# A change to a kernel

A Trainium2 kernel in raw Bass. Each change is traced through the code before it is run; then its result is given, and at the end why.

## The inputs

From the reference program:

~~~python
kernel_name = 'mk_hybrid_d1_jaxref_r8_fd46b3'
~~~

The reference program's inputs, by name, type and shape:

~~~text
L0_attn_a_X: float32 [1, 2048, 128]
L0_attn_a_Wq: float32 [4, 128, 128]
L0_attn_a_Wk: float32 [4, 128, 128]
L0_attn_a_Wv: float32 [4, 128, 128]
L0_attn_a_Wg: float32 [4, 128, 128]
L0_attn_a_Wo: float32 [4, 128, 128]
L0_attn_a_W1: float32 [4, 128, 256]
L0_attn_a_W2: float32 [4, 256, 128]
L0_attn_a_ln_scale: float32 [128]
L0_attn_a_ln_bias: float32 [128]
L0_attn_a_gn_scale: float32 [4, 128]
L0_attn_a_gn_bias: float32 [4, 128]
L0_attn_b_conv_w: float32 [128, 1, 4]
L0_attn_b_conv_b: float32 [128]
L0_attn_b_qk_w: float32 [256, 128]
L0_attn_b_v_w: float32 [256, 128]
L0_attn_b_g_w: float32 [256, 128]
L0_attn_b_g_b: float32 [256]
L0_attn_b_o_w: float32 [128, 256]
L0_attn_b_ln_g: float32 [128]
L0_attn_b_ln_b: float32 [128]
L0_attn_b_freqs: float32 [16, 16]
L0_attn_b_gamma: float32 [16, 1, 1]
L0_ffn_gate_w: float32 [8, 128]
L0_ffn_shared_gate: float32 [256, 128]
L0_ffn_shared_up: float32 [256, 128]
L0_ffn_shared_down: float32 [128, 256]
L0_ffn_r_gate: float32 [8, 256, 128]
L0_ffn_r_up: float32 [8, 256, 128]
L0_ffn_r_down: float32 [8, 128, 256]
~~~

## The kernel

This version passes the check below. Parts that the changes do not touch are left out, as marked.

~~~python
from contextlib import ExitStack
import numpy as np
import concourse.bass as bass
from concourse import mybir
ALU = mybir.AluOpType
ACT = mybir.ActivationFunctionType
AX = mybir.AxisListType
F32 = mybir.dt.float32
I32 = mybir.dt.int32
P = 128
T = 2048
NCH = T // P
D = 128
LAYERS, HEADS, DH, FA = 4, 8, 16, 256
QUARTER = HEADS // 2
GROUPS = NCH // 2
# ... lines 17 to 22 stand in the diff
STEP_SCALE = (3 / 8) ** 0.2
SEED_SCALE = -(STEP_SCALE / 2) ** (1 / 3)
SEED = float(0x5F3759DF) + float(np.log2(-SEED_SCALE)) * 2.0 ** 23 - 2.0 ** 31 + 30000.0
def routing_tables():
    earlier = (np.arange(P)[:, None] < np.arange(P)[None, :]).astype(np.float32)
    ones = np.ones((P, P), np.float32)
    rows = [EXPERTS - np.arange(EXPERTS), np.arange(TILES),
            (np.arange(EXPERTS * NCH) % NCH != 0)]
    return np.concatenate([earlier, ones] + [np.tile(r.astype(np.float32)[None], (P, 1)) for r in rows], 1)
def retention_tables():
    gam = (np.float32(1.0) - np.exp(np.linspace(np.log(1 / 32), np.log(1 / 64), HEADS))
           .astype(np.float32)).astype(np.float64)
    inv = (np.float32(1.0) / np.power(np.float32(10000.0), np.arange(0, DH, 2, dtype=np.float32)
                                      / np.float32(DH))).astype(np.float32)
    ang = (np.arange(T, dtype=np.float32)[:, None] * inv[None, :]).astype(np.float64)
    cos, sin = np.cos(ang), np.sin(ang)
    i = np.arange(T) % P
    up = gam[None, :] ** i[:, None]
    down = gam[None, :] ** (-i[:, None].astype(np.float64))
    ct = np.zeros((T, 2, HEADS, DH // 2, 2))
    st = np.zeros((T, 2, HEADS, DH // 2, 2))
# ... lines 44 to 47 left out
    rot = np.stack([ct.reshape(NCH, P, 256), st.reshape(NCH, P, 256)], 0)
    rot = np.ascontiguousarray(rot.transpose(2, 0, 1, 3)).astype(np.float32)
    head = np.arange(D) // DH
    hm = (head[:, None] % QUARTER == np.arange(QUARTER)[None, :]).astype(np.float32)
    block = (head[:, None] == head[None, :]).astype(np.float32)
    causal = (np.arange(P)[:, None] <= np.arange(P)[None, :]).astype(np.float32)
    dec = np.repeat((gam[head] ** P)[:, None], NCH, 1)
    dec[:, NCH - 1] = 0.0
    eye = np.eye(P, dtype=np.float32)
    small = np.concatenate([eye, causal, block, hm, dec, routing_tables()], 1).astype(np.float32)
    return rot, np.ascontiguousarray(small)
def wait(eng, sem, value):
    if isinstance(value, int) and value <= 0:
        return
    eng.wait_ge(sem, value)
def spread(ap, axis, n):
    shape = list(ap.shape)
    shape[axis] = n
    return ap.broadcast_to(shape)
def build(nc, a, outs):
    ctx = ExitStack()
    with ctx:
        def sb(name, shape, dt=F32):
            return ctx.enter_context(nc.sbuf_tensor(name, shape, dt))
        def sem(name):
            return ctx.enter_context(nc.semaphore(name))
        xin = sb("xin", [P, NCH, D])
        resid = sb("resid", [P, NCH, D])
        stats = sb("next_stats", [P, NCH, 6])
        small = sb("small", [P, 5 * P + QUARTER + NCH + EXPERTS + TILES + EXPERTS * NCH])
        eye, causal, block = small[:, 0:P], small[:, P:2 * P], small[:, 2 * P:3 * P]
        headmask = small[:, 3 * P:3 * P + QUARTER]
        decay = small[:, 3 * P + QUARTER:3 * P + QUARTER + NCH]
        banks = ctx.enter_context(nc.psum_tensor("banks", [P, 8, 512], F32))
        at = 3 * P + QUARTER + NCH
        route = {}
        for name, n in (("earlier", P), ("ones", P), ("rev", EXPERTS), ("tile_no", TILES),
                        ("restart", EXPERTS * NCH)):
            route[name] = small[:, at:at + n]
            at += n
        ffn_w = {
            "gate": sb("gate_sb", [P, EXPERTS]),
            "s_gu": sb("s_gu_sb", [P, 4, P]),
# ... lines 91 to 104 stand in the diff
              "o": sb("o_sb", [P, 2, D]), "g_b": sb("g_b_sb", [P, 2]), "conv_w": sb("conv_w_sb", [P, 4]),
              "conv_b": sb("conv_b_sb", [P, 1]), "ln_g": sb("ln_g_sb", [P, D]),
# ... lines 107 to 117 stand in the diff
    yield
    eng.wait_ge(chain, n)
    eng.tensor_tensor(tmp, y, y, ALU.mult).then_inc(chain, 1)
    yield
# ... lines 122 to 139 left out
    eng.scalar_tensor_tensor(out=out, in0=tmp, scalar=5 * STEP_SCALE ** 4, in1=y, op0=ALU.add,
                             op1=ALU.mult).then_inc(done, 1)
def rsqrt(*args):
    for _ in rsqrt_steps(*args):
# ... lines 144 to 150 stand in the diff
        def sb(name, shape, dt=F32):
            return ctx.enter_context(nc.sbuf_tensor(name, shape, dt))
        def sem(name):
            return ctx.enter_context(nc.semaphore(name))
# ... lines 155 to 162 left out
        stats = sb("stats", [P, 4, 6])
# ... lines 164 to 178 left out
        qk = sb("qk", [P, RING, 2, 2, D])
        qkT = sb("qkT", [P, RING, 2, 2, P])
        qexp = sb("qexp", [P, 2, 2, QUARTER, P])
        ve = sb("ve", [P, RING, 2, 4, 2, 2, DH])
        th = sb("th", [P, RING, 2, D])
        gate = sb("gate", [P, RING, 2, D])
        gs = sb("gs", [P, RING, 2, D])
        gb = sb("gb", [P, RING, 2, D])
# ... lines 187 to 189 left out
        yT = sb("yT", [P, 2, P])
        yc = sb("yc", [P, RING, 2, D])
        sq = sb("sq", [P, 2, D])
        gyT = sb("gyT", [P, 2, P])
# ... lines 194 to 205 stand in the diff
            "v_mean", "v_centred",
            "qkT_sb", "qexp_act", "att_raw", "yT_sb", "yc_sb", "sq_ready", "gyT_sb", "xzT_sb", "v_sb",
            "h_sb", "hT_sb",
            "rot_sum", "att_masked_rest", "gsb_ready",
# ... lines 210 to 215 left out
        def pair(t, g):
            p2 = (g & (GROUPS - 1)) * 2
            return t[:, bass.ds(p2, 2), :]
        def layer(g):
            return (g >> 3) & (LAYERS - 1)
        LAG = 7
        def run(step):
            def go(eng):
                for t in range(STEPS + LAG):
                    step(t, t % RING, lambda n: 0 <= t - n < STEPS)
            return go
        with nc.Block() as blk:
            @blk.sync
            def _(sp):
                x_by_chunk = a["X"].rearrange("b (c p) d -> p (b c) d", p=P)
                sp.dma_start(xin[:, 0:EARLY], x_by_chunk[:, 0:EARLY]).then_inc(s["loaded_early_x"], 16)
                sp.dma_start(small[:], a["small"]).then_inc(loaded_small, 16)
                for n, name in enumerate(("Wq", "Wk", "Wv", "Wg")):
                    sp.dma_start(wqkvg[:, 0, n, :], a[name][0]).then_inc(s["loaded_first"], 16)
                for at in range(EARLY, NCH, 4):
                    sp.dma_start(rot[:, :, at:at + 4], a["rot"][:, :, at:at + 4]).then_inc(s["loaded_w"], 16)
                for n, name in enumerate(("Wq", "Wk", "Wv", "Wg")):
                    sp.dma_start(wqkvg[:, 1:, n, :], a[name][1:].rearrange("l c d -> c l d")) \
                      .then_inc(s["loaded_w"], 16)
                sp.dma_start(wo[:], a["Wo"].rearrange("l c d -> c l d")).then_inc(s["loaded_w"], 16)
                sp.dma_start(w1[:], a["W1"].rearrange("l c f -> c l f")).then_inc(s["loaded_w"], 16)
                sp.dma_start(w2[:], a["W2"].rearrange("l (f c) d -> c l f d", c=P)).then_inc(s["loaded_w"], 16)
                sp.dma_start(ffn_w["gate"][:], a["gateT"]).then_inc(loaded_ffn, 16)
# ... lines 244 to 251 stand in the diff
                   .then_inc(s["loaded_first"], 16)
                act.dma_start(lnsb[:, 1:2], a["ln_bias"].rearrange("(c o) -> c o", o=1)) \
                   .then_inc(s["loaded_first"], 16)
                act.dma_start(xin[:, EARLY:], a["X"].rearrange("b (c p) d -> p (b c) d", p=P)[:, EARLY:]) \
                   .then_inc(loaded_x, 16)
                act.dma_start(rot[:, :, 0:EARLY], a["rot"][:, :, 0:EARLY]).then_inc(s["loaded_early_rot"], 16)
                for dst, name in ((gns, "gn_scale"), (gnb, "gn_bias")):
                    act.dma_start(dst[:], a[name].partition_broadcast(P)).then_inc(s["loaded_w"], 16)
                act.wait_ge(s["loaded_first"], 16 * N_FIRST)
                def raw_scores(g, c):
                    wait(act, s["y_ready"], 2 * g + c - 1)
                    wait(act, s["att_ready"], 2 * g + c + 1)
                    act.activation(att[:, c, HALF:HEADS], b_att[:, HALF:HEADS], ACT.Copy) \
                       .then_inc(s["att_raw"], 1)
                def step(t, u, on):
                    if on(4):
                        g, v = t - 4, (u - 4) % RING
                        wait(act, s["gyt_ready"], g - 3)
                        wait(act, s["ytok_ready"], g + 1)
                        act.activation(yc[:, v].rearrange("p a b -> p (a b)"), b_y[:, 0:256], ACT.Copy) \
                           .then_inc(s["yc_sb"], 1)
                    if on(2):
                        g, v = t - 2, (u - 2) % RING
                        wait(act, s["qkt_ready"], g + 1)
                        wait(act, s["y_ready"], 2 * g - 6)
                        act.activation(qkT[:, v].rearrange("p a b c -> p (a b c)"), b_t, ACT.Copy) \
                           .then_inc(s["qkT_sb"], 1)
                    if on(2):
                        g, v = t - 2, (u - 2) % RING
                        wait(act, s["qkT_sb"], g + 1)
                        wait(act, s["att_ready"], 2 * g - 2)
                        for hd in range(QUARTER):
                            ins = act.activation(qexp[:, v % 2, :, hd, :], qkT[:, v, 0], ACT.Copy,
                                                 scale=headmask[:, hd:hd + 1])
                        ins.then_inc(s["qexp_act"], 1)
                    if on(7):
# ... lines 288 to 290 left out
                        act.activation(hT[:].rearrange("p a b -> p (a b)"), b_t, ACT.Copy) \
# ... lines 292 to 304 left out
                    if on(3):
# ... lines 306 to 308 left out
                        act.activation(yT[:].rearrange("p a b -> p (a b)"), b_y[:, 0:256], ACT.Copy) \
                           .then_inc(s["yT_sb"], 1)
                    if on(5):
# ... lines 312 to 314 left out
                        act.activation(gyT[:].rearrange("p a b -> p (a b)"), b_xz[:, 0:256], ACT.Copy) \
                           .then_inc(s["gyT_sb"], 1)
                    if on(4):
                        g, v = t - 4, (u - 4) % RING
# ... lines 319 to 321 left out
                    if on(0):
# ... lines 323 to 326 left out
                        for c in range(2):
                            src = b_vg[:, 256 * c:256 * c + D].rearrange("p (q j d) -> p q j d", q=4, j=2)
                            dst = ve[:, v, c].rearrange("p q e j d -> p q (e j) d")[:, :, 0:4:3, :]
                            act.activation(dst, src, ACT.Copy)
# ... lines 331 to 339 left out
                           .then_inc(s["h_sb"], 1)
                run(step)(act)
            @blk.gpsimd
# ... lines 343 to 349 stand in the diff
                    pool.tensor_tensor(att[:, c, HALF:HEADS], att[:, c, HALF:HEADS],
# ... lines 351 to 356 stand in the diff
                        pool.wait_ge(s["loaded_w"], 16 * N_W)
                        pool.tensor_scalar(gns[:], gns[:], 0.5, None, ALU.mult).then_inc(s["halved"], 1)
                        pool.tensor_scalar(gnb[:], gnb[:], 0.5, None, ALU.mult).then_inc(s["halved"], 1)
                        pool.wait_ge(s["halved"], 2)
                    if on(2):
                        g, v = t - 2, (u - 2) % RING
                        wait(pool, s["gate_ready"], g + 1)
                        wait(pool, s["gy_ready"], g - 3)
                        for dst, tab in ((gs, gns), (gb, gnb)):
                            row = spread(tab[:, bass.ds(layer(g), 1), :], 1, 2)
                            ins = pool.tensor_tensor(dst[:, v], gate[:, v], row, ALU.mult)
                        ins.then_inc(s["gsb_ready"], 1)
                    if on(1):
                        g, v = t - 1, (u - 1) % RING
                        wait(pool, s["rot_ready"], g + 1)
                        wait(pool, s["kv_ready"], g - 3)
                        wait(pool, s["qkt_ready"], g - 3)
                        pool.tensor_tensor(qk[:, v].rearrange("p a b c -> p (a b c)"),
                                           cosq[:].rearrange("p a b -> p (a b)"),
                                           sinq[:].rearrange("p a b -> p (a b)"), ALU.add) \
                            .then_inc(s["rot_sum"], 1)
                    if on(2):
                        masked(t - 2, 0)
                run(step)(pool)
            @blk.tensor
            def _(pe):
                pe.wait_ge(s["loaded_first"], 16 * N_FIRST)
                pe.wait_ge(loaded_small, 16)
                pe.wait_ge(s["zeroed"], 2)
                def scores(g, v, c):
# ... lines 387 to 389 left out
                    for hh in range(2):
                        rows = slice(64 * hh, 64 * hh + 64)
                        ins = pe.matmul(b_att[:, 4 * hh:4 * hh + 4, :], qkT[rows, v, 1, c],
                                        qexp[rows, v % 2, c], start=True, stop=True)
# ... lines 394 to 410 left out
                def step(t, u, on):
                    w = (u - 3) % RING
                    if isinstance(t, int) and t == 5:
                        pe.wait_ge(s["loaded_w"], 16 * N_W)
# ... lines 415 to 424 left out
                    if on(7):
# ... lines 426 to 428 left out
                        for n in range(4):
                            ins = pe.transpose(b_t[:, n * P:n * P + P],
                                               h[:, n // 2, (n % 2) * P:(n % 2) * P + P], eye)
# ... lines 432 to 435 left out
                    if on(7):
# ... lines 437 to 443 left out
                        for c in range(2):
                            for f in range(2):
                                ins = pe.matmul(b_sum[:, c * P:c * P + P], hT[:, 2 * c + f],
                                                w2[:, bass.ds(layer(g), 1), f, :], start=(f == 0),
# ... lines 448 to 521 left out
            def _(dve):
# ... lines 523 to 539 left out
                def normalise_input(part, lo, hi):
                    dve.wait_ge(s["start_rs"], part + 1)
# ... lines 542 to 545 left out
                    dve.wait_ge(s["resid_init"], part + 1)
                def centre_values(part, lo, hi):
# ... lines 548 to 550 left out
                    dve.wait_ge(s["v_mean"], part + 1)
# ... lines 552 to 558 left out
                dve.wait_ge(s["loaded_early_x"], 16)
                input_statistics(0, 0, EARLY, 2)
                normalise_input(0, 0, EARLY)
                dve.wait_ge(s["zeroed"], 2)
                dve.wait_ge(s["loaded_first"], 16 * N_FIRST)
                centre_values(0, 0, 1)
                def masked(g, c):
                    wait(dve, s["y_ready"], 2 * g + c - 1)
                    wait(dve, s["att_ready"], 2 * g + c + 1)
                    dve.tensor_tensor(att[:, c, 0:HALF], b_att[:, 0:HALF],
                                      spread(causal.unsqueeze(1), 1, HALF), ALU.mult).then_inc(s["att_masked"], 1)
# ... lines 570 to 609 left out
                def step(t, u, on):
                    if isinstance(t, int) and t == 1:
                        dve.wait_ge(loaded_x, 16)
                        input_statistics(1, EARLY, NCH, 2 + 3 + RS_LINKS)
                        dve.wait_ge(loaded_small, 16)
                        dve.wait_ge(s["loaded_early_rot"], 16)
                    if isinstance(t, int) and t == EARLY // 2:
                        normalise_input(1, EARLY, NCH)
                        dve.wait_ge(s["loaded_w"], 16 * N_W)
# ... lines 619 to 640 left out
                    if on(6):
                        for c in range(2):
                            ins = dve.bn_stats(stats[:, 2 + c],
                                               resid[:, bass.ds(((t - 6) & 7) * 2 + c, 1), :])
# ... lines 645 to 652 left out
                    if hi > lo:
                        for n in range(lo, hi):
                            ins = dve.bn_aggr(mv[:, n], stats[:, n])
# ... lines 656 to 669 left out
                    if on(1):
                        next(newton)
                        gates(t - 1, (u - 1) % RING)
# ... lines 673 to 675 left out
                    if hi > lo:
                        wait(dve, s["xzt_ready"], t)
                        for n in range(lo, hi):
                            g = t if n < 2 else t - 6
                            ins = dve.tensor_scalar(xz[:, n], resid[:, bass.ds((g & 7) * 2 + n % 2, 1), :],
# ... lines 681 to 685 left out
                    if on(5):
                        g, yv = t - 5, yc[:, v5].rearrange("p c (a d) -> p (c a) d", d=DH)
                        dve.tensor_tensor(yv, yv, spread(rs[:, 4:20].unsqueeze(2), 2, DH), ALU.mult) \
# ... lines 689 to 705 left out
                    if isinstance(t, int) and t >= STEPS:
                        for g in ([GROUPS - LAG - 1] if t == STEPS else []) + [GROUPS - LAG + t - STEPS]:
                            dve.wait_ge(s["x_next"], STEPS - GROUPS + g + 1)
                            p2 = slice(2 * g, 2 * g + 2)
                            dve.tensor_tensor(xin[:, p2], xin[:, p2], resid[:, p2], ALU.add) \
                               .then_inc(s["joined"], 1)
                            dve.wait_ge(s["joined"], g + 1)
                            for c in range(2 * g, 2 * g + 2):
                                dve.bn_stats(out_stats[:, c], xin[:, c])
                run(step)(dve)
def ffn_semaphores(nc, ctx):
    names = ("ones_set", "aggr_done", "rs_chain", "rs_ready", "xn_ready", "xnT_psum",
             "xnT_ready", "logits_ready", "route_chain", "hot_ready", "ranks_ready", "slot_ready",
             "expert_ready", "top_ready", "score_tanh", "xs_ready", "gate_psum", "up_psum", "gate_silu", "hs_ready",
             "shared_ready", "shared_added", "scattered", "xt_psum", "xtT_ready",
             "gu_ready", "silr_ready", "hr_ready", "y_psum", "yt_ready",
# ... lines 722 to 736 stand in the diff
        def sb(name, shape, dt=F32):
            return ctx.enter_context(nc.sbuf_tensor(f"ffn{call}_{name}", shape, dt))
        mv = sb("mv", [P, NCH, 2])
        var, vy, vt, rs = (sb(n, [P, NCH]) for n in ("var", "vy", "vt", "rs"))
        xn = sb("xn", [P, NCH, D])
        xnT = sb("xnT", [P, NCH, P])
        top_logit = sb("top_logit", [P, NCH])
        tied = sb("tied", [P, NCH, EXPERTS])
        first = sb("first", [P, NCH])
        hot = sb("hot", [P, EXPERTS, NCH])
        upto = sb("upto", [P, EXPERTS, NCH])
        place = sb("place", [P, EXPERTS, NCH])
        ntiles, tiles_upto, tiles_before, all_one = (sb(n, [P, EXPERTS]) for n in
                                                     ("ntiles", "tiles_upto", "tiles_before", "all_one"))
        slot_f = sb("slot_f", [P, NCH])
        slot = sb("slot", [P, NCH], mybir.dt.uint32)
        past = sb("past", [P, TILES, EXPERTS])
# ... lines 754 to 772 stand in the diff
                    step(t, t % RING, t // RING, lambda lag: 0 <= t - lag < TILES)
            return go
        with nc.Block() as blk:
            @blk.sync
            def _(sp):
                if tables:
                    tables.load(sp)
# ... lines 780 to 790 stand in the diff
                        sp.wait_ge(s["added"], b + 1)
                        part = slice(BLK * b, BLK * b + BLK)
                        sp.dma_start(rows[:, part], x[:, part]).then_inc(s["out_stored"], 16)
                    sp.wait_ge(s["out_stored"], 16 * NCH // BLK)
            @blk.gpsimd
            def _(pool):
                pool.memset(all_one[:], 1.0).then_inc(s["ones_set"], 1)
# ... lines 798 to 824 stand in the diff
                    act.wait_ge(s["xnT_psum"], b + 1)
                    act.activation(xnT[:, 4 * b:4 * b + 4].rearrange("p a b -> p (a b)"), banks[:, b, :],
                                   ACT.Copy).then_inc(s["xnT_ready"], 1)
                act.wait_ge(s["top_ready"], 1)
                act.activation(score[:], top_logit[:], ACT.Tanh, scale=0.5).then_inc(s["score_tanh"], 1)
                for b in range(NCH // BLK):
                    act.wait_ge(s["gate_psum"], b + 1)
                    wait(act, s["hs_ready"], b)
# ... lines 833 to 839 stand in the diff
                        wait(act, s["gu_ready"], t - 1)
                        act.activation(xtT[:, v], banks[:, v, 0:P], ACT.Copy).then_inc(s["xtT_ready"], 1)
                    if on(1):
                        j, v = t - 1, (u + 1) % 2
                        wait(act, s["gu_ready"], j + 1)
# ... lines 845 to 861 stand in the diff
                        ins = pe.transpose(banks[:, b, (c % 4) * P:(c % 4) * P + P], xn[:, c], eye)
                    ins.then_inc(s["xnT_psum"], 1)
                def logits(b):
                    pe.wait_ge(s["xnT_ready"], b + 1)
                    for c in range(4 * b, 4 * b + 4):
                        ins = pe.matmul(banks[:, 4, c * EXPERTS:(c + 1) * EXPERTS], xnT[:, c], w["gate"][:],
                                        start=True, stop=True)
                    ins.then_inc(s["logits_ready"], 1)
                def shared_half(b, first, freed, done):
                    wait(pe, s[freed], b)
                    rhs = xnT[:, BLK * b:BLK * b + BLK].rearrange("p a b -> p (a b)")
# ... lines 873 to 888 left out
                def shared_down(b):
                    pe.wait_ge(s["hs_ready"], b + 1)
                    wait(pe, s["shared_added"], b)
                    for c in range(BLK):
# ... lines 893 to 898 left out
                pe.matmul(banks[:, 5, 0:P], route["earlier"], hot2, start=True, stop=True)
                pe.matmul(banks[:, 5, P:2 * P], route["ones"], hot2, start=True, stop=True) \
                  .then_inc(s["ranks_ready"], 1)
                shared_up(0)
                for b in range(NCH // BLK):
                    if b + 1 < NCH // BLK:
                        shared_gate(b + 1)
                        shared_up(b + 1)
                    shared_down(b)
                pe.wait_ge(s["shared_added"], NCH // BLK)
# ... lines 909 to 917 stand in the diff
                        wait(pe, s["wt_rest"], j + 1)
                        wait(pe, s["xtT_ready"], j + 1)
                        wait(pe, s["hr_ready"], j - 1)
                        for n in range(4):
                            ins = pe.matmul(banks[:, 2 + v, n * P:n * P + P],
                                            wt[:, (u - 1) % RING, n * P:n * P + P], xtT[:, v],
                                            start=True, stop=True)
                        ins.then_inc(s["gu_ready"], 1)
                    if on(2):
                        j, v = t - 2, u % 2
                        wait(pe, s["yt_ready"], j - 1)
                        wait(pe, s["hr_ready"], j + 1)
                        for f in range(2):
                            ins = pe.matmul(banks[:, 4 + v, 0:P], hr[:, v, f * P:f * P + P],
                                            wt[:, (u - 2) % RING, 2 * FE + f * D:2 * FE + f * D + D],
                                            start=(f == 0), stop=(f == 1))
                        ins.then_inc(s["y_psum"], 1)
                run(step)(pe)
            @blk.vector
            def _(dve):
                for c in range(NCH):
                    ins = dve.bn_aggr(mv[:, c], stats[:, c])
# ... lines 940 to 945 left out
                for c in range(NCH):
                    dve.tensor_scalar(xn[:, c], x[:, c], mv[:, c, 0:1], rs[:, c:c + 1],
# ... lines 948 to 953 left out
                if tables:
                    tables.angle(dve)
                rev = route["rev"]
                logits = banks[:, 4, 0:NCH * EXPERTS].rearrange("p (c e) -> p c e", e=EXPERTS)
# ... lines 958 to 960 left out
                link(dve.tensor_tensor(tied[:], logits, spread(top_logit[:].unsqueeze(2), 2, EXPERTS),
                                       ALU.is_equal))
                link(dve.tensor_tensor(tied[:], tied[:], spread(rev.unsqueeze(1), 1, NCH), ALU.mult))
                link(dve.tensor_reduce(first[:], tied[:], AX.X, ALU.max))
                dve.tensor_tensor(hot[:], spread(first[:].unsqueeze(1), 1, EXPERTS),
                                  spread(rev.unsqueeze(2), 2, NCH), ALU.is_equal).then_inc(s["hot_ready"], 1)
# ... lines 967 to 972 left out
                def shared_add(b):
                    dve.wait_ge(s["shared_ready"], b + 1)
                    part = x[:, BLK * b:BLK * b + BLK]
                    dve.tensor_tensor(part, part, banks[:, 6, :].rearrange("p (c d) -> p c d", c=BLK),
# ... lines 977 to 984 stand in the diff
                dve.wait_ge(s["ranks_ready"], 1)
                within, total = banks[:, 5, 0:P], banks[:, 5, P:2 * P]
                up2, pl2 = upto[:].rearrange("p e c -> p (e c)"), place[:].rearrange("p e c -> p (e c)")
                link(dve.tensor_tensor_scan(up2, route["restart"], total, 0.0, ALU.mult, ALU.add))
# ... lines 989 to 996 left out
                link(dve.scalar_tensor_tensor(out=place[:], in0=spread(tiles_before[:].unsqueeze(2), 2, NCH),
# ... lines 998 to 1000 left out
                dve.tensor_copy(slot[:], slot_f[:]).then_inc(s["slot_ready"], 1)
                for b in range(1, NCH // BLK):
                    scaled(b)
                shared_hidden(0)
                link(dve.tensor_tensor(past[:], spread(route["tile_no"].unsqueeze(2), 2, EXPERTS),
                                       spread(tiles_upto[:].unsqueeze(1), 1, TILES), ALU.is_ge))
                link(dve.tensor_reduce(expert_f[:], past[:], AX.X, ALU.add))
                dve.tensor_scalar(expert_of[:], expert_f[:], float(EXPERTS - 1), None, ALU.min) \
                   .then_inc(s["expert_ready"], 1)
                dve.wait_ge(s["expert_ready"], 1)
                for b in range(NCH // BLK):
                    if b + 1 < NCH // BLK:
                        shared_hidden(b + 1)
                        if tables and b == 0:
                            tables.last_decays(dve)
                        elif tables:
                            tables.whole_turns(dve, b - 1)
                    elif tables:
                        tables.whole_turns(dve, 2)
                    shared_add(b)
                def step(t, u, k, on):
# ... lines 1022 to 1028 stand in the diff
                        wait(dve, s["silr_ready"], j + 1)
                        wait(dve, s["y_psum"], j - 1)
                        dve.tensor_tensor(hr[:, v], silr[:, v], banks[:, 2 + v, FE:2 * FE], ALU.mult) \
                           .then_inc(s["hr_ready"], 1)
# ... lines 1033 to 1039 stand in the diff
                    tables.inverse(dve)
# ... lines 1041 to 1047 stand in the diff
                        for c in range(BLK * b, BLK * b + BLK):
                            dve.bn_stats(stats[:, c], x[:, c])
def oscillator(nc, a, x, stats, eye, banks, w, tabs, ffn_sems):
    NB, W = 4, T // 4
# ... lines 1052 to 1054 left out
    ctx = ExitStack()
    with ctx:
        def sb(name, shape, dt=F32):
            return ctx.enter_context(nc.sbuf_tensor("osc_" + name, shape, dt))
# ... lines 1059 to 1061 left out
        xn = sb("xn", [P, NCH, D])
        xT = sb("xT", [P, 3 + T])
        xc = sb("xc", [P, T])
# ... lines 1065 to 1068 left out
        qT = sb("qT", [P, HALF, 1 + T])
# ... lines 1070 to 1075 left out
        one = sb("one", [P, W])
# ... lines 1077 to 1079 left out
        on = sb("on", [P, 2, 4, D])
        s = {n: ctx.enter_context(nc.semaphore(f"osc_{n}")) for n in (
            "edges", "aggr_done", "rs_chain", "rs_ready", "xn_ready", "xt_psum", "xT_ready",
# ... lines 1083 to 1086 left out
            "halved")}
        RL = RS_LINKS
        def affine(eng, b):
            eng.wait_ge(s["on_ready"], b + 1)
            row = lambda n: spread(w[n][:].unsqueeze(1), 1, 4)
# ... lines 1092 to 1094 left out
        with nc.Block() as blk:
            @blk.gpsimd
            def _(pool):
                pool.memset(xT[:, 0:3], 0.0).then_inc(s["edges"], 1)
                pool.memset(qT[:, :, 0:1], 0.0).then_inc(s["edges"], 1)
                pool.memset(one[:], 1.0).then_inc(s["edges"], 1)
                pool.tensor_scalar(w["g_b"][:], w["g_b"][:], 0.5, None, ALU.mult).then_inc(s["halved"], 1)
                for k in range(4):
                    pool.tensor_scalar(taps[:, k], eye, w["conv_w"][:, k:k + 1], None, ALU.mult) \
                        .then_inc(s["taps_ready"], 1)
                def keys(b):
                    pool.wait_ge(s["qT_ready"], b + 1)
                    wait(pool, s["sum_chain"], b - 1)
                    blk_t = slice(W * b, W * b + W)
# ... lines 1109 to 1122 left out
                clear_ffn_semaphores(pool, ffn_sems)
            @blk.scalar
            def _(act):
                act.wait_ge(s["edges"], 3)
                act.wait_ge(s["halved"], 1)
                def transposed(b):
                    act.wait_ge(s["xt_psum"], b + 1)
                    act.activation(xT[:, 3 + W * b:3 + W * b + W], banks[:, XT_BANKS[b], :], ACT.Copy) \
# ... lines 1131 to 1172 left out
            def _(pe):
# ... lines 1174 to 1183 left out
                def transposes(b):
# ... lines 1185 to 1187 left out
                    ins.then_inc(s["xt_psum"], 1)
# ... lines 1189 to 1260 left out
            def _(dve):
# ... lines 1262 to 1345 left out
                def add_out(b):
                    dve.wait_ge(s["affine"], 2 * b + 2)
                    part = x[:, 4 * b:4 * b + 4]
                    dve.tensor_tensor(part, part, on[:, b % 2], ALU.add).then_inc(s["out_ready"], 1)
# ... lines 1350 to 1367 left out
class OscillatorTables:
    def __init__(self, nc, a, tabs, weights, sem, scratch):
        self.nc, self.a, self.weights = nc, a, weights
        self.cos, self.dec, self.rdec = tabs["cos"], tabs["dec"], tabs["rdec"]
        def sb(name, shape):
            return scratch.enter_context(nc.sbuf_tensor(name, shape, F32))
        self.times, self.turns = sb("times", [P, T]), sb("turns", [P, 2, T])
        self.flat = sb("flat", [P, 256])
        self.rows = [nc.dram_tensor(f"power_rows{n}", (16, T), F32).ap() for n in range(2)]
        self.rows_out, self.flat_in, self.inverted, self.inverse_out, self.spread_in = (
            sem("tab_" + n) for n in ("rows_out", "flat_in", "inverted", "inverse_out", "spread_in"))
# ... lines 1379 to 1385 left out
    def load(self, sp):
# ... lines 1387 to 1397 left out
        for f in range(2):
            sp.dma_start(self.rows[0][8 * f:8 * f + 8, :], self.dec[0:P:DH, f, :]).then_inc(self.rows_out, 16)
        sp.wait_ge(self.rows_out, 32)
        sp.dma_start(self.flat[:], self.rows[0].rearrange("h (b t) -> (h b) t", t=256)) \
          .then_inc(self.flat_in, 16)
    def load_inverse(self, sp):
# ... lines 1404 to 1407 left out
        for f in range(2):
            for h in range(8):
                sp.dma_start(self.rdec[DH * h:DH * h + DH, f, :],
                             self.rows[1][8 * f + h, :].partition_broadcast(DH)).then_inc(self.spread_in, 16)
    LOADS = 12
    DOUBLINGS, BY_POOL = 11, 9
    def decays(self, pool):
# ... lines 1415 to 1417 left out
        pool.wait_ge(self.loaded, 16 * self.LOADS)
# ... lines 1419 to 1439 left out
    def angle(self, dve):
        cos = self.cos
        dve.wait_ge(self.loaded, 16 * self.LOADS)
        for f in range(2):
            self.link(dve, dve.tensor_scalar(cos[:, f], self.times[:], self.freqs[:, f:f + 1], None, ALU.mult))
    def whole_turns(self, dve, part):
        cos, turns = self.cos, self.turns
        if part == 0:
            self.link(dve, dve.tensor_scalar(turns[:], cos[:], float(np.pi / 2), 1 / (2 * np.pi), ALU.add,
                                             ALU.mult))
        elif part == 1:
# ... lines 1451 to 1472 left out
NAMES = ("X", "Wq", "Wk", "Wv", "Wg", "Wo", "W1", "W2", "ln_scale", "ln_bias", "gn_scale", "gn_bias")
def kernel(**inputs):
# ... lines 1475 to 1478 left out
    arrays = {n: np.ascontiguousarray(inputs["L0_attn_a_" + n]) for n in NAMES}
    arrays["rot"], arrays["small"] = retention_tables()
    arrays["gateT"] = np.ascontiguousarray(inputs["L0_ffn_gate_w"].T)
    sh = [np.asarray(inputs["L0_ffn_shared_" + n]) for n in ("gate", "up", "down")]
    ro = [np.asarray(inputs["L0_ffn_r_" + n]) for n in ("gate", "up", "down")]
    arrays["s_gu"] = np.ascontiguousarray(np.concatenate([sh[0], sh[1]], 0).T).reshape(D, 4, P)
    arrays["s_down"] = np.ascontiguousarray(sh[2].T.reshape(2, P, D).transpose(1, 0, 2))
    up = np.concatenate([ro[0], ro[1]], 1).transpose(2, 0, 1)
    down = ro[2].transpose(0, 2, 1).reshape(EXPERTS, 2, P, D).transpose(2, 0, 1, 3)
    arrays["routed"] = np.ascontiguousarray(np.concatenate([up, down.reshape(P, EXPERTS, 2 * D)], 2))
    b = {n: inputs["L0_attn_b_" + n] for n in ("qk_w", "v_w", "g_w", "g_b", "o_w", "conv_w", "conv_b",
                                               "ln_g", "ln_b", "freqs", "gamma")}
    arrays["o_qk"] = np.ascontiguousarray(b["qk_w"].T)
    arrays["o_v"] = np.ascontiguousarray(b["v_w"].T).reshape(D, 2, P)
    arrays["o_g"] = np.ascontiguousarray(b["g_w"].T).reshape(D, 2, P)
    arrays["o_o"] = np.ascontiguousarray(b["o_w"].T.reshape(2, P, D).transpose(1, 0, 2))
    arrays["o_conv_w"] = np.ascontiguousarray(b["conv_w"].reshape(D, 4))
    arrays["o_g_b"] = np.ascontiguousarray(b["g_b"].reshape(2, P).T)
    for n in ("conv_b", "ln_g", "ln_b"):
# ... lines 1498 to 1503 stand in the diff
    out = nc.dram_tensor("out", (1, T, D), F32, kind="ExternalOutput").ap()
    build(nc, aps, out)
    r = run_bass_kernel_spmd(nc, [{"in_" + n: v for n, v in arrays.items()}], core_ids=[0])
    return r.results[0]["out"]
~~~

## The check

Each version is built for the chip and then run in the instruction-level simulator with its race detector on. The run must end, and the outputs must be finite and agree with the reference within bounds. A version can fail by a data race, a semaphore race, a deadlock, NaN or inf, wrong values, a read of memory that it has not written, or a refusal by the build. The simulator fills memory that was never written with NaN and refuses most reads of bytes that still belong to an earlier tile.

## Change 1, to the kernel above

~~~diff
--- before.py
+++ after.py
@@ -17,6 +17,8 @@
 STEPS = LAYERS * GROUPS
 EPS = 1e-5
 RING = 4
+ROW = D + 1
+XT_RING = 8
 EXPERTS, FE = 8, 256
 TILES = NCH + EXPERTS
 ROUND = 12582912.0
@@ -91,14 +93,15 @@
             "s_down": sb("s_down_sb", [P, 2, D]),
             "routed": sb("routed_sb", [P, EXPERTS, 2 * FE + 2 * D]),
         }
-        rows_in = nc.dram_tensor("rows_in", (TILES * P, D), F32).ap()
-        rows_out = nc.dram_tensor("rows_out", (TILES * P, D), F32).ap()
+        token_ids = sb("token_ids", [P, NCH + TILES], I32)
+        rows_in = [nc.dram_tensor(f"rows_in{n}", (TILES * P, ROW), F32).ap() for n in range(2)]
+        rows_back = nc.dram_tensor("rows_back", (T + TILES * P, D), F32).ap()
         ffn_sems = ffn_semaphores(nc, ctx)
         loaded_x = sem("loaded_x")
         loaded_small = sem("loaded_small")
         loaded_ffn = sem("loaded_ffn")
         retention(nc, a, xin, resid, stats, (eye, causal, block, headmask, decay), small, banks,
-                  loaded_x, loaded_small, ffn_w, rows_in, loaded_ffn)
+                  loaded_x, loaded_small, ffn_w, rows_in, token_ids, loaded_ffn)
         tabs = {"cos": sb("cos_tab", [P, 2, T]), "dec": sb("dec_tab", [P, 2, T]),
                 "rdec": sb("rdec_tab", [P, 2, T])}
         ow = {"qk": sb("qk_sb", [P, 256]), "v": sb("v_sb", [P, 2, P]), "g": sb("g_sb", [P, 2, P]),
@@ -107,11 +110,11 @@
               "ln_b": sb("ln_b_sb", [P, D])}
         with ExitStack() as scratch:
             tables = OscillatorTables(nc, a, tabs, ow, sem, scratch)
-            ffn(nc, 0, xin, stats, ffn_w, rows_in, rows_out, eye, route, banks, loaded_ffn, ffn_sems,
-                tables, None)
+            ffn(nc, 0, xin, stats, ffn_w, rows_in, rows_back, token_ids, eye, route, banks, loaded_ffn,
+                ffn_sems, tables, None)
         oscillator(nc, a, xin, stats, eye, banks, ow, tabs, ffn_sems)
-        ffn(nc, 1, xin, stats, ffn_w, rows_in, rows_out, eye, route, banks, loaded_ffn, ffn_sems,
-            None, outs)
+        ffn(nc, 1, xin, stats, ffn_w, rows_in, rows_back, token_ids, eye, route, banks, loaded_ffn,
+            ffn_sems, None, outs)
 def rsqrt_steps(eng, v, y, tmp, chain, count, done, out):
     n = count + 1
     eng.tensor_scalar(y.bitcast(I32), v.bitcast(I32), -0.5, SEED, ALU.mult, ALU.add).then_inc(chain, 1)
@@ -144,7 +147,7 @@
         pass
 RS_LINKS = 7
 def retention(nc, a, xin, resid, out_stats, consts, small, banks, loaded_x, loaded_small, ffn_w, rows_in,
-              loaded_ffn):
+              token_ids, loaded_ffn):
     eye, causal, block, headmask, decay = consts
     ctx = ExitStack()
     with ctx:
@@ -194,12 +197,12 @@
         h = sb("h", [P, 2, FA])
         hT = sb("hT", [P, 4, P])
         vmean = sb("vmean", [P, LAYERS, HEADS])
-        zero_rows = sb("zero_rows", [P, TILES, D])
+        zero_rows = sb("zero_rows", [P, TILES, ROW])
         b_qk, b_vg = banks[:, 0, :], banks[:, 1, :]
         b_att = banks[:, 2:4, :].rearrange("p b (h n) -> p (b h) n", n=P)
         b_y, b_sum, b_xz, b_t = banks[:, 4, :], banks[:, 5, :], banks[:, 6, :], banks[:, 7, :]
         s = {n: sem(n) for n in (
-            "loaded_early_x", "loaded_early_rot", "loaded_first", "loaded_w", "zeroed", "halved",
+            "loaded_early_x", "loaded_early_rot", "loaded_first", "loaded_w", "loaded_ids", "zeroed", "halved",
             "start_chain", "start_rs", "resid_init",
             "qk_ready", "vg_ready", "qkt_ready", "att_ready", "kv_ready", "y_ready", "ytok_ready",
             "gyt_ready", "wo_ready", "xzt_ready", "w1_ready", "ht_ready", "w2_ready",
@@ -244,8 +247,11 @@
                 sp.dma_start(ffn_w["s_gu"][:], a["s_gu"]).then_inc(loaded_ffn, 16)
                 sp.dma_start(ffn_w["s_down"][:], a["s_down"]).then_inc(loaded_ffn, 16)
                 sp.dma_start(ffn_w["routed"][:], a["routed"]).then_inc(loaded_ffn, 16)
-                sp.wait_ge(s["zeroed"], 3)
-                sp.dma_start(rows_in.rearrange("(j p) d -> p j d", p=P), zero_rows[:]).then_inc(loaded_ffn, 16)
+                sp.dma_start(token_ids[:], a["token_ids"]).then_inc(s["loaded_ids"], 16)
+                sp.wait_ge(s["zeroed"], 4)
+                for rows in rows_in:
+                    sp.dma_start(rows.rearrange("(j p) d -> p j d", p=P), zero_rows[:]) \
+                      .then_inc(loaded_ffn, 16)
             @blk.scalar
             def _(act):
                 act.dma_start(lnsb[:, 0:1], a["ln_scale"].rearrange("(c o) -> c o", o=1)) \
@@ -343,7 +349,7 @@
             def _(pool):
                 pool.memset(ve[:], 0.0).then_inc(s["zeroed"], 1)
                 pool.memset(state[:], 0.0).then_inc(s["zeroed"], 1)
-                pool.memset(zero_rows[:], 0.0).then_inc(s["zeroed"], 1)
+                pool.memset(zero_rows[:, :, 0:D], 0.0).then_inc(s["zeroed"], 1)
                 pool.wait_ge(loaded_small, 16)
                 def masked(g, c):
                     wait(pool, s["att_raw"], 2 * g + c + 1)
@@ -351,6 +357,11 @@
                                        spread(causal.unsqueeze(1), 1, HALF), ALU.mult) \
                         .then_inc(s["att_masked_rest"], 1)
                 def step(t, u, on):
+                    if t == 4:
+                        pool.wait_ge(s["loaded_ids"], 16)
+                        pool.tensor_copy(zero_rows[:, :, D:ROW].bitcast(I32),
+                                         token_ids[:, NCH:].unsqueeze(2)) \
+                            .then_inc(s["zeroed"], 1)
                     if on(3):
                         masked(t - 3, 1)
                     if isinstance(t, int) and t == 2:
@@ -722,15 +733,17 @@
              "added", "out_stored", "wt_ready", "wt_rest")
     one = {n: ctx.enter_context(nc.semaphore("ffn_" + n)) for n in names}
     ring = {n: [ctx.enter_context(nc.semaphore(f"ffn_{n}{r}")) for r in range(RING)]
-            for n in ("x_loaded", "stored", "gathered")}
+            for n in ("stored", "gathered")}
+    ring["x_loaded"] = [ctx.enter_context(nc.semaphore(f"ffn_x_loaded{r}")) for r in range(XT_RING)]
     return {"one": one, **ring}
 def clear_ffn_semaphores(pool, sems):
     for name, one in sems["one"].items():
         if name != "scattered":
             pool.sem_clear(one)
-    for one in sems["x_loaded"] + sems["stored"]:
+    for one in sems["x_loaded"] + sems["gathered"]:
         pool.sem_clear(one)
-def ffn(nc, call, x, stats, w, rows_in, rows_out, eye, route, banks, loaded_ffn, sems, tables, outs):
+def ffn(nc, call, x, stats, w, rows_in, rows_back, token_ids, eye, route, banks, loaded_ffn, sems, tables,
+        outs):
     BLK = 4
     ctx = ExitStack()
     with ctx:
@@ -754,19 +767,21 @@
         expert_f = sb("expert_f", [P, TILES])
         expert_of = sb("expert_of", [P, TILES], I32)
         score = sb("score", [P, NCH])
-        xs = sb("xs", [P, NCH, D])
+        xs = sb("xs", [P, NCH, ROW])
         sil = sb("sil", [P, 2, 512])
         hs = sb("hs", [P, 2, 2, 512])
         s, x_loaded, stored, gathered = (sems[n] for n in ("one", "x_loaded", "stored", "gathered"))
-        xt = sb("xt", [P, RING, D])
+        xt = sb("xt", [P, XT_RING, ROW])
         xtT = sb("xtT", [P, 2, P])
         wt = sb("wt", [P, RING, 2 * FE + 2 * D])
         silr = sb("silr", [P, 2, FE])
         hr = sb("hr", [P, 2, FE])
         yt = sb("yt", [P, RING, D])
         yg = sb("yg", [P, NCH, D])
-        POOL_COLS = 320
-        LAG = 3
+        ACT_COLS = 512
+        LAG = 2
+        LOADS = 6
+        stored_before = call * 16 * TILES // RING
         def run(step):
             def go(eng):
                 for t in range(TILES + LAG):
@@ -780,11 +795,19 @@
                 sp.wait_ge(s["scattered"], 16 * NCH * (call + 1))
                 def step(t, u, k, on):
                     if on(0):
-                        wait(sp, s["xt_psum"], t - RING + 1)
-                        sp.dma_start(xt[:, u], rows_in[t * P:t * P + P, :]).then_inc(x_loaded[u], 16)
+                        v = t % XT_RING
+                        if t >= XT_RING:
+                            sp.wait_ge(stored[u], stored_before + (t - XT_RING) // RING * 16 + 16)
+                        sp.dma_start(xt[:, v], rows_in[call][t * P:t * P + P, :]).then_inc(x_loaded[v], 16)
                 run(step)(sp)
                 if tables:
                     tables.load_inverse(sp)
+                for r in range(RING):
+                    sp.wait_ge(stored[r], stored_before + 16 * TILES // RING)
+                by_chunk = rows_back[0:T].rearrange("(c p) d -> p c d", p=P)
+                for b in range(NCH // BLK):
+                    part = slice(BLK * b, BLK * b + BLK)
+                    sp.dma_start(yg[:, part], by_chunk[:, part]).then_inc(gathered[b], 16)
                 if outs is not None:
                     rows = outs.rearrange("b (c p) d -> p (b c) d", p=P)
                     for b in range(NCH // BLK):
@@ -798,27 +821,18 @@
                 if tables:
                     tables.decays(pool)
                 pool.wait_ge(s["slot_ready"], 1)
-                pool.wait_ge(loaded_ffn, 16 * 5)
+                pool.wait_ge(loaded_ffn, 16 * LOADS)
                 for c in range(NCH):
                     pool.wait_ge(s["xs_ready"], c // BLK + 1)
                     pool.indirect_dma_start(
-                        rows_in, bass.IndirectOffsetOnAxis(ap=slot[:, c:c + 1], axis=0),
+                        rows_in[call], bass.IndirectOffsetOnAxis(ap=slot[:, c:c + 1], axis=0),
                         xs[:, c], None).then_inc(s["scattered"], 16)
-                pool.wait_ge(s["expert_ready"], 1)
-                def step(t, u, k, on):
-                    if on(0):
-                        e = pool.value_load(expert_of[0:1, t:t + 1], min_val=0, max_val=EXPERTS - 1)
-                        wait(pool, s["y_psum"], t - RING + 1)
-                        part = w["routed"][:, bass.ds(e, 1), 0:POOL_COLS]
-                        pool.tensor_copy(wt[:, u, 0:POOL_COLS], part) \
-                            .then_inc(s["wt_ready"], 1)
-                run(step)(pool)
-                for r in range(RING):
-                    pool.wait_ge(stored[r], 16 * TILES // RING)
-                for c in range(NCH):
+                for j in range(TILES):
+                    pool.wait_ge(s["yt_ready"], j + 1)
+                    token = xt[:, j % XT_RING, D:ROW].bitcast(mybir.dt.uint32)
                     pool.indirect_dma_start(
-                        yg[:, c], None, rows_out,
-                        bass.IndirectOffsetOnAxis(ap=slot[:, c:c + 1], axis=0)).then_inc(gathered[c // BLK], 16)
+                        rows_back, bass.IndirectOffsetOnAxis(ap=token, axis=0),
+                        yt[:, j % RING], None).then_inc(stored[j % RING], 16)
             @blk.scalar
             def _(act):
                 for b in range(NCH // 4):
@@ -833,7 +847,13 @@
                     act.activation(sil[:].rearrange("p a b -> p (a b)"),
                                    banks[:, 0:2, :].rearrange("p a b -> p (a b)"), ACT.Silu) \
                        .then_inc(s["gate_silu"], 1)
+                act.wait_ge(s["expert_ready"], 1)
                 def step(t, u, k, on):
+                    if on(0):
+                        e = act.value_load(expert_of[0:1, t:t + 1], min_val=0, max_val=EXPERTS - 1)
+                        wait(act, s["y_psum"], t - RING + 1)
+                        act.activation(wt[:, u, 0:ACT_COLS], w["routed"][:, bass.ds(e, 1), 0:ACT_COLS],
+                                       ACT.Copy).then_inc(s["wt_ready"], 1)
                     if on(0):
                         v = u % 2
                         act.wait_ge(s["xt_psum"], t + 1)
@@ -845,17 +865,12 @@
                         wait(act, s["hr_ready"], j - 1)
                         act.activation(silr[:, v], banks[:, 2 + v, 0:FE], ACT.Silu) \
                            .then_inc(s["silr_ready"], 1)
-                    if on(3):
-                        j = t - 3
-                        wait(act, s["yt_ready"], j + 1)
-                        act.dma_start(rows_out[j * P:j * P + P, :], yt[:, j % RING]) \
-                           .then_inc(stored[j % RING], 16)
                 run(step)(act)
                 if tables:
                     tables.sine(act)
             @blk.tensor
             def _(pe):
-                pe.wait_ge(loaded_ffn, 16 * 5)
+                pe.wait_ge(loaded_ffn, 16 * LOADS)
                 def transposes(b):
                     for c in range(4 * b, 4 * b + 4):
                         pe.wait_ge(s["xn_ready"], c + 1)
@@ -909,9 +924,9 @@
                 def step(t, u, k, on):
                     if on(0):
                         v = u % 2
-                        wait(pe, x_loaded[u], k * 16 + 16)
+                        wait(pe, x_loaded[t % XT_RING], t // XT_RING * 16 + 16)
                         wait(pe, s["xtT_ready"], t - 1)
-                        pe.transpose(banks[:, v, 0:P], xt[:, u], eye).then_inc(s["xt_psum"], 1)
+                        pe.transpose(banks[:, v, 0:P], xt[:, t % XT_RING, 0:D], eye).then_inc(s["xt_psum"], 1)
                     if on(1):
                         j, v = t - 1, (u + 1) % 2
                         wait(pe, s["wt_ready"], j + 1)
@@ -977,8 +992,9 @@
                                       ALU.add).then_inc(s["shared_added"], 1)
                 def scaled(b):
                     part = slice(BLK * b, BLK * b + BLK)
-                    dve.tensor_tensor(xs[:, part], xn[:, part], spread(score[:, part].unsqueeze(2), 2, D),
+                    dve.tensor_tensor(xs[:, part, 0:D], xn[:, part], spread(score[:, part].unsqueeze(2), 2, D),
                                       ALU.mult).then_inc(s["xs_ready"], 1)
+                dve.tensor_copy(xs[:, :, D:ROW].bitcast(I32), token_ids[:, 0:NCH].unsqueeze(2))
                 dve.wait_ge(s["score_tanh"], 1)
                 link(dve.tensor_scalar(score[:], score[:], 0.5, 0.5, ALU.mult, ALU.add))
                 scaled(0)
@@ -1022,7 +1038,7 @@
                     if on(0):
                         e = dve.value_load(expert_of[0:1, t:t + 1], min_val=0, max_val=EXPERTS - 1)
                         wait(dve, s["y_psum"], t - RING + 1)
-                        dve.tensor_copy(wt[:, u, POOL_COLS:], w["routed"][:, bass.ds(e, 1), POOL_COLS:]) \
+                        dve.tensor_copy(wt[:, u, ACT_COLS:], w["routed"][:, bass.ds(e, 1), ACT_COLS:]) \
                            .then_inc(s["wt_rest"], 1)
                     if on(1):
                         j, v = t - 1, (u + 1) % 2
@@ -1033,7 +1049,7 @@
                     if on(2):
                         j, v, r = t - 2, u % 2, (u - 2) % RING
                         wait(dve, s["y_psum"], j + 1)
-                        wait(dve, stored[r], j // RING * 16)
+                        wait(dve, stored[r], stored_before + j // RING * 16)
                         dve.tensor_copy(yt[:, r], banks[:, 4 + v, 0:P]).then_inc(s["yt_ready"], 1)
                 run(step)(dve)
                 if tables:
@@ -1041,7 +1057,7 @@
                     tables.finish(dve)
                 for b in range(NCH // BLK):
                     part = slice(BLK * b, BLK * b + BLK)
-                    dve.wait_ge(gathered[b], 16 * BLK * (call + 1))
+                    dve.wait_ge(gathered[b], 16)
                     dve.tensor_tensor(x[:, part], x[:, part], yg[:, part], ALU.add).then_inc(s["added"], 1)
                     if call == 0:
                         dve.wait_ge(s["added"], b + 1)
@@ -1498,6 +1514,7 @@
         arrays["o_" + n] = b[n]
     arrays["freqs"] = np.ascontiguousarray(b["freqs"].reshape(2, P).T)
     arrays["gamma"] = np.ascontiguousarray(np.repeat(b["gamma"].reshape(-1), DH).reshape(2, P).T)
+    arrays["token_ids"] = np.arange(T + TILES * P, dtype=np.int32).reshape(-1, P).T.copy()
     arrays["times"] = np.arange(T, dtype=np.float32)
     aps = {n: nc.dram_tensor("in_" + n, v.shape, mybir.dt.from_np(v.dtype), kind="ExternalInput").ap()
            for n, v in arrays.items()}
~~~

### Trace

1. The hunks in order.
- Constants: `ROW` = 129, `XT_RING` = 8.
- `build`: new SBUF `token_ids` [128, 40] I32; `rows_in` becomes two DRAM tensors [3072, 129]; `rows_out` becomes `rows_back` [5120, 128]; the calls pass them on.
- `retention`: `zero_rows` widens to 129; new semaphore `loaded_ids`.
- SP there: loads `token_ids`, waits `zeroed` 4, stores `zero_rows` twice on `loaded_ffn`.
- Pool there: memset of columns 0:128 only; at t == 4 a copy of ids into column 128.
- `ffn_semaphores`: 8 `x_loaded`; `gathered` is cleared, `stored` no longer.
- `ffn`: `xs` and `xt` widen, `xt` ring 8, `LAG` 2, `LOADS` 6, `stored_before`.
- SP: `xt` reload waits `stored`; plain loads of `yg` on `gathered[b]`.
- Pool: weight copy and gather removed; scatter of `yt` by the token column of `xt`.
- ACT: takes `wt[:, u, 0:512]`; its store at `on(3)` goes.
- PE: `LOADS`, ring index, transpose of columns 0:128.
- DVE: id column into `xs`; `wt` from 512; `stored` offset; `gathered` 16.
- Host: `token_ids` array.

2. Does `zeroed` still mean what its waiters take it to mean? Increments come from Pool only: `ve` 1, `state` 2, memset 3, id copy 4. PE and DVE wait 2 as before. SP waits 4 as its last act in the block, so only the two stores stand behind it. The id copy waits `loaded_ids` 16, and that DMA is issued before SP blocks, so no cycle forms. The memset writes columns 0:128 and the copy column 128, disjoint bytes, together all 129 columns.

3. `loaded_ffn` counts gate, s_gu, s_down, routed, and two row stores: 6 × 16 = 96 = `16 * LOADS`. The old value 5 had one row store, which agrees. Both waiters ask for the full total.

4. Token values. `arange(5120).reshape(-1, P).T` gives `token_ids[p, c]` = 128c + p. Columns 0:16 hold 0..2047, matching `(c p) d -> p c d` for x and for `by_chunk`. Columns 16:40 hold 2048 + 128j + p, so an unfilled slot of tile j carries its own row, at most 5119, inside `rows_back`. Each token takes one slot, so indices in one scatter are unique, as the Trainium skill, DMA: Bandwidth & Descriptors, requires. Call 1 uses `rows_in[1]`, untouched by call 0, so no stale ids repeat. All rows 0..2047 are rewritten in each call before `yg` reads them.

5. As fp32 bits the ids are subnormals, finite. The copies are I32 to I32 with values under 2^24, DMAs move bytes, and PE transposes `0:D` only. No NaN and no rounding arises there. Offsets are multiples of 4 bytes with row pitch 516.

6. Is the id column of `xs` ordered before the scatter reads it? The line `dve.tensor_copy(xs[:, :, D:ROW].bitcast(I32), token_ids[:, 0:NCH].unsqueeze(2))` has no increment. After it DVE issues `link(dve.tensor_scalar(score...))` and `scaled(0)`, which increments `xs_ready`. Pool waits `slot_ready` 1 and `xs_ready` c // 4 + 1, both from later DVE instructions. The Trainium skill, PSUM — Partial Sum Buffer, states that the VectorE queue is strict FIFO and that engine-attached updates fire on completion; it does not state in so many words that completion follows the queue. `link` sits between; its body is left out. The kernel's `ins = ...; ins.then_inc` loops rest on the same order, and several DVE instructions intervene. `scaled` writes columns 0:128 only, so no overlapping write. A small doubt stays. `token_ids` was loaded in `retention`, where Pool waited `loaded_ids`, one block earlier.

7. The `xt` ring. Slot t % 8 is reloaded at t ≥ 8 after `stored[u]`, u = t % 4 = (t − 8) % 4. Pool scatter j increments `stored[j % 4]`, bringing it to `stored_before` + (j // 4 + 1)·16. At t = 8: `stored[0]` ≥ 16, scatter 0. At t = 13: `stored[1]` ≥ 32, scatter 5. At t = 23: `stored[3]` ≥ 64, scatter 15. Each is tile t − 8, the last reader of the token column. The dropped `xt_psum` wait is covered: scatter j follows `yt_ready` j + 1, `y_psum`, `hr_ready`, `gu_ready`, `xtT_ready`, `xt_psum`, hence the transpose of tile j.

8. Can two scatters fill one `stored[r]` wait? Scatter j + 4 needs `yt_ready` j + 5, and DVE copies `yt` for tile j + 4 only after `stored[r]` ≥ `stored_before` + (j + 4) // 4 · 16, which is scatter j complete. One DMA per semaphore is in flight. That same wait protects the `yt` slot. At j = 0..3 of call 1 the value is `1 * 16 * 24 // 4` = 96, the total of six scatters in call 0, already met; in call 0 `wait` skips 0. The increment from 16 to 32 by scatter 4 is not ordered with SP's wait for 16 at t = 8, but the value 16 is a full, settled count that only scatter 0 can produce.

9. `x_loaded[v]`: PE waits t // 8 · 16 + 16: 16 at t = 0, 32 at t = 8, 48 at t = 23. The next load on that semaphore follows `stored`, which follows PE's wait. Pool reads the token column after `yt_ready`, which lies behind PE's `x_loaded` wait through the chain of step 7.

10. Deadlock? The load of tile t needs scatter t − 8, which needs only tiles up to t − 8. ACT at step t waits `y_psum` t − 3 (tile t − 4, PE step t − 2), then copies `wt`; PE needs `wt_ready` j + 1 at step j + 1. ACT's `expert_ready` wait follows its shared Silu loop; DVE raises `expert_ready` after `shared_hidden(0)`, which needs only ACT's b = 0, while ACT's b = 1 needs `hs_ready` 1. No cycle. `LAG` 2 gives t up to 25, so `on(2)` reaches tile 23; no printed `on(3)` remains.

11. `wt` slot u: ACT writes 0:512, DVE 512:768, each after `y_psum` t − 3, the last PE read of tile t − 4. The gate and up matmuls read 0:512 after both waits; the down matmuls of tile j come one step later on PE. ScalarE Copy from SBUF fp32 with a register-held offset is the same access pattern Pool and DVE use, `e` loaded on ACT itself after `expert_ready`. ACT handles it on its own sequencer; the Trainium skill does not say more.

12. `rows_back` and `yg`. SP waits all four `stored[r]` for +96, so all 24 scatters have landed. `gathered[b]`, b = 0..3, gets one DMA, 16; DVE waits 16. It is cleared in the oscillator block, after call 0's waits, and `stored` is kept, as `stored_before` assumes. In call 1 SP's output stores wait `added`, issued after the `yg` loads. `tables.load_inverse(sp)` precedes those loads and waits on DVE's `inverse`, which runs before the `gathered` waits; its waits are left out. Call 1's scatters follow call 0's `yg` reads by two blocks.

13. Space grows per partition by 160 bytes, 96 in `zero_rows`, 64 in `xs`, and 4128 − 2048 in `xt`, about 2.3 KiB; the total cannot be formed. Seven semaphores net of none removed: 4 more `x_loaded` plus `loaded_ids` makes 5, correcting that count.

14. No certain fault appears. Possible ones, in order: a builder refusal of the strided index view or of space, then a race report on the unsignalled id copy. The riskiest new access is the reload of `xt` over a token column still read by a scatter, closed by `sp.wait_ge(stored[u], stored_before + (t - XT_RING) // RING * 16 + 16)`. The version is expected to pass.

Verdict before the run: it passes the check (chance of passing: 72 in 100).

### Result

The version passed the check. It also gave the right result on a Trainium2 chip.

## Why change 1 passed

A near version failed with a semaphore race:

~~~text
SemaphoreRace: Pool (I-12148) drains, which waits for semaphore $134 ffn_stored0 to reach 192, the software DGE's count for the DMAs it queued on it, but the semaphore is at 96 after being decremented or cleared without a dma_reset: on hardware Pool is still waiting (dma_reset the semaphore before clearing it).
~~~

From that version to this one:

~~~diff
--- before.py
+++ after.py
@@ -741,5 +741,5 @@
         if name != "scattered":
             pool.sem_clear(one)
-    for one in sems["x_loaded"] + sems["stored"] + sems["gathered"]:
+    for one in sems["x_loaded"] + sems["gathered"]:
         pool.sem_clear(one)
 def ffn(nc, call, x, stats, w, rows_in, rows_back, token_ids, eye, route, banks, loaded_ffn, sems, tables,
@@ -782,4 +782,5 @@
         LAG = 2
         LOADS = 6
+        stored_before = call * 16 * TILES // RING
         def run(step):
             def go(eng):
@@ -797,5 +798,5 @@
                         v = t % XT_RING
                         if t >= XT_RING:
-                            sp.wait_ge(stored[u], (t - XT_RING) // RING * 16 + 16)
+                            sp.wait_ge(stored[u], stored_before + (t - XT_RING) // RING * 16 + 16)
                         sp.dma_start(xt[:, v], rows_in[call][t * P:t * P + P, :]).then_inc(x_loaded[v], 16)
                 run(step)(sp)
@@ -803,5 +804,5 @@
                     tables.load_inverse(sp)
                 for r in range(RING):
-                    sp.wait_ge(stored[r], 16 * TILES // RING)
+                    sp.wait_ge(stored[r], stored_before + 16 * TILES // RING)
                 by_chunk = rows_back[0:T].rearrange("(c p) d -> p c d", p=P)
                 for b in range(NCH // BLK):
@@ -1049,5 +1050,5 @@
                         j, v, r = t - 2, u % 2, (u - 2) % RING
                         wait(dve, s["y_psum"], j + 1)
-                        wait(dve, stored[r], j // RING * 16)
+                        wait(dve, stored[r], stored_before + j // RING * 16)
                         dve.tensor_copy(yt[:, r], banks[:, 4 + v, 0:P]).then_inc(s["yt_ready"], 1)
                 run(step)(dve)
~~~

The change moves the increments of `stored[r]` from `act.dma_start` to `pool.indirect_dma_start`, so they become software-DGE semaphores. Each gets 24 // 4 = 6 scatters a call, 96, and 192 over both calls.

The near version kept `sems["stored"]` in `clear_ffn_semaphores`. After call 0 the clear took `ffn_stored0` back to 0, and call 1 raised it to 96. Pool's drain waits for 192, the count of all DMAs it queued on that semaphore. Those are the message's two numbers.

The rule comes from the message: such a semaphore may not be cleared without a `dma_reset` if Pool queues further DMAs on it and then drains, or, as the message puts it, on hardware Pool is still waiting. That hang on a chip is not run.

Of the ring semaphores, this version clears `sems["x_loaded"] + sems["gathered"]` only, both fed by `sp.dma_start`. `stored` runs on, and `stored_before = call * 16 * TILES // RING`, 96 in call 1, shifts its three waits: the `xt` reload, the wait before the `yg` loads, and the `yt` copy. Without the shift they would be met at once by call 0's count (not run).

In the earlier kernel the clear of `stored` was safe because ACT issued those stores; the Pool-fed `scattered` and `gathered` were left uncleared.

The trace in hindsight. Steps 7, 8 and 12 decided it: `stored` is kept and all three waits carry `stored_before`. Step 12 missed why a clear is barred: Pool's drain counts its queued DMAs.

Step 13, "Seven semaphores", is false and corrected there to 5. Step 10 is also false where it says that scatter t − 8 "needs only tiles up to t − 8": PE step t − 6 waits for the load of tile t − 6 and transposes it before the down matmuls of tile t − 8, so that load is needed too. SP issues it before the load of tile t, so still no cycle forms.

Step 6 rested on the left-out `link`, step 10 on the left-out `shared_hidden`, step 12 on the left-out waits of `load_inverse`, step 13 on an unformed total.

The build settles space, the strided index view and ACT's register offset. The detector raised nothing on the unsignalled id copy. The chip run gave right values, which does not prove that order on every schedule.

To carry over. When a change moves a semaphore's DMA increments onto the GpSimd queue, check that no `sem_clear` without a `dma_reset` still names it, and that every wait in a later call adds the count left by earlier calls.
